# A change to a kernel

A Trainium2 kernel in Tile for eight cores. Each change is traced through the code before it is run; then its result is given, and at the end why.

## The inputs

From the reference program:

~~~python
kernel_name = 'mk_xattn_ffn_d1_seqx_r4_12f050'
~~~

The reference program's inputs, by name, type and shape, before any split over the cores:

~~~text
x: bfloat16 [8, 256, 512]
ctx_2048: bfloat16 [8, 256, 512]
L0_xattn_time_decay: bfloat16 [512]
L0_xattn_time_first: bfloat16 [512]
L0_ffn_gate_kernel: bfloat16 [512, 8]
L0_ffn_wi_0: bfloat16 [8, 512, 512]
L0_ffn_wi_1: bfloat16 [8, 512, 512]
L0_ffn_wo: bfloat16 [8, 512, 512]
~~~

## The kernel

This version passes the check below.

~~~python
import concourse.bass as bass
from concourse import mybir
from concourse.libnrt import PhysicalAddress, get_dma_mask_from_physical, logical_to_physical_core_id
from concourse.masks import make_identity
F32 = mybir.dt.float32
F16 = mybir.dt.float16
BF = mybir.dt.bfloat16
I32 = mybir.dt.int32
ALU = mybir.AluOpType
ACT = mybir.ActivationFunctionType
AX = mybir.AxisListType
ET = mybir.EngineType
EPS = 1e-5
T, C, E = 256, 512, 8
CH = 64
NOV = 7
NCH = E + NOV
def input_shard_spec():
    b = ("core_a", "core_b", "hbm")
    return {"x": (b, None, None), "ctx_2048": (b, None, None)}
def kernel(tc, ins, outs):
    nc = tc.nc
    x, ctx = ins["x"], ins["ctx_2048"]
    td, tf = ins["L0_xattn_time_decay"], ins["L0_xattn_time_first"]
    gate = ins["L0_ffn_gate_kernel"]
    wi0, wi1, wo = ins["L0_ffn_wi_0"], ins["L0_ffn_wi_1"], ins["L0_ffn_wo"]
    out = outs[0]
    V, S, G, PE = nc.vector, nc.scalar, nc.gpsimd, nc.tensor
    with (
        tc.sbuf_pool(name="c", bufs=1) as cp,
        tc.sbuf_pool(name="w", bufs=1) as wp,
        tc.psum_pool(name="acc", bufs=1) as acc,
        tc.psum_pool(name="ps", bufs=2) as ps,
    ):
        mine = [cp.tile([128, 256], BF, name=f"mine{q}") for q in range(4)]
        every = [cp.tile([128, 8, 256], BF, name=f"every{q}") for q in range(4)]
        xs = cp.tile([128, 2, C], BF, name="xs")
        xn = cp.tile([128, 2, C], BF, name="xn")
        x1s = cp.tile([128, 2, C], F32, name="x1s")
        wi = wp.tile([128, E, 2, 4, 512], BF, name="wi")
        wos = wp.tile([128, E, 4, 512], BF, name="wos")
        idf = cp.tile([128, 128], F32, name="idf")
        idb = cp.tile([128, 128], BF, name="idb")
        one = cp.tile([128, 128], BF, name="one")
        tri = cp.tile([128, 128], BF, name="tri")
        io64 = cp.tile([128, 1, CH], BF, name="io64")
        iov = cp.tile([128, NOV * CH], F16, name="iov")
        io7 = cp.tile([1, NOV, 1], F32, name="io7")
        one8 = cp.tile([128, E], F32, name="one8")
        mk = cp.tile([128, 2, E], BF, name="mk")
        cw = cp.tile([128, 2, E], F32, name="cw")
        cwb = cp.tile([128, 2, E], BF, name="cwb")
        def small(shape, name, dt=F32):
            return cp.tile(shape, dt, name=name)
        with tc.manual_schedule():
            with tc.sbuf_pool(name="k", bufs=1) as kp:
                S.preload_act_table_set("natural_log_exp_and_others")
                cs = kp.tile([128, 2, C], BF, name="cs")
                tds, tfs = kp.tile([128, 4], BF, name="tds"), kp.tile([128, 4], BF, name="tfs")
                gs = kp.tile([128, 4, E], BF, name="gs")
                nc.sync.dma_start(out=xs[:, 0, :], in_=x[0, 0:128, :])
                S.dma_start(out=xs[:, 1, :], in_=x[0, 128:256, :])
                nc.sync.dma_start(out=cs[:], in_=ctx[0].rearrange("(i p) c -> p i c", p=128))
                S.dma_start(out=tds[:], in_=td.rearrange("(p j) -> p j", j=4))
                S.dma_start(out=tfs[:], in_=tf.rearrange("(p j) -> p j", j=4))
                nc.sync.dma_start(out=gs[:], in_=gate.rearrange("(p j) e -> p j e", j=4))
                for e in range(E):
                    nc.sync.dma_start(out=wi[:, e, 0], in_=wi0[e].rearrange("(p k) m -> p k m", k=4))
                    nc.sync.dma_start(out=wi[:, e, 1], in_=wi1[e].rearrange("(p k) m -> p k m", k=4))
                for h in range(2):
                    for e in range(E):
                        nc.sync.dma_start(out=wos[:, e, :, 256 * h:256 * h + 256],
                                          in_=wo[e, :, 256 * h:256 * h + 256].rearrange("(p k) m -> p k m", k=4))
                wub = kp.tile([128, 512], BF, name="wub")
                epsc = kp.tile([128, 1], F32, name="epsc")
                V.memset(wub[:], 0.0)
                V.memset(epsc[:], EPS)
                V.memset(one[:], 1.0)
                V.memset(one8[:], 1.0)
                make_identity(nc, idf[:])
                G.memset(tri[:], 1.0)
                G.affine_select(out=tri[:], in_=tri[:], pattern=[[1, 128]], compare_op=ALU.is_ge, fill=0.0, base=0, channel_multiplier=-1)
                V.tensor_copy(idb[:], idf[:])
                aa = kp.tile([128, 4, T + 1], F32, name="aa")
                bb = kp.tile([128, 4, T + 1], F32, name="bb")
                G.memset(bb[:, :, 0], 1e-35)
                def warm(n):
                    wu = ps.tile([128, 512], F32, name="h")
                    for _ in range(n):
                        PE.matmul(wu[:], wub[:, :128], wub[:], start=True, stop=True)
                warm(10)
                kn = kp.tile([128, 2, C], F32, name="kn")
                mv = kp.tile([128, 2, 2], F32, name="mv")
                lv = kp.tile([128, 2], F32, name="lv")
                rs = kp.tile([128, 2], F32, name="rs")
                st = kp.tile([128, 2, 6], F32, name="st")
                for i in range(2):
                    V.bn_stats(st[:, i, :], xs[:, i, :])
                    V.bn_aggr(mv[:, i, :], st[:, i, :])
                    S.activation(lv[:, i:i + 1], mv[:, i, 1:2], ACT.Ln, bias=epsc[:])
                    S.activation(rs[:, i:i + 1], lv[:, i:i + 1], ACT.Exp, scale=-0.5)
                for i in range(2):
                    V.tensor_scalar(kn[:, i, :], xs[:, i, :], mv[:, i, 0:1], rs[:, i:i + 1], ALU.subtract, ALU.mult)
                etd, ew = kp.tile([128, 4], F32, name="etd"), kp.tile([128, 4], F32, name="ew")
                tfc, eu = kp.tile([128, 4], F32, name="tfc"), kp.tile([128, 4], F32, name="eu")
                G.tensor_scalar(tfc[:], tfs[:], 64.0, None, ALU.min)
                S.activation(etd[:], tds[:], ACT.Exp)
                S.activation(eu[:], tfc[:], ACT.Exp)
                S.activation(ew[:], etd[:], ACT.Exp, scale=-1.0)
                deu = kp.tile([128, 4, 128], F32, name="deu")
                for j in range(4):
                    (V if j < 2 else G).tensor_scalar(deu[:, j, :], idf[:], eu[:, j:j + 1], None, ALU.mult)
                vT = kp.tile([128, 4, T], BF, name="vT")
                xT = kp.tile([128, 4, T], BF, name="xT")
                vps = ps.tile([128, 4, T], BF, name="y")
                for j in range(4):
                    for i in range(2):
                        PE.transpose(vps[:, j, 128 * i:128 * i + 128], cs[:, i, j::4], idb[:])
                S.copy(vT[:], vps[:])
                kT = [ps.tile([128, 2, T], F32, name="g") for _ in range(2)]
                for i in range(2):
                    for j in range(4):
                        PE.transpose(kT[j // 2][:, j % 2, 128 * i:128 * i + 128], kn[:, i, j::4], idf[:])
                gm = ps.tile([128, 1, E], F32, name="y")
                for j in range(4):
                    PE.matmul(gm[:, 0, :], one[:], gs[:, j, :], start=(j == 0), stop=(j == 3))
                gc = kp.tile([128, 4, E], F32, name="gc")
                gch = kp.tile([128, 2, 4, E], BF, name="gch")
                V.scalar_tensor_tensor(gc[:], gm[:].to_broadcast([128, 4, E]), -1.0 / C, gs[:], ALU.mult, ALU.add)
                V.tensor_copy(gch[:, 0], gc[:])
                V.tensor_tensor(gch[:, 1], gc[:], gch[:, 0], ALU.subtract)
                G.tensor_scalar(aa[:, :, 0], vT[:, :, 0], 1e-35, None, ALU.mult)
                nm = kp.tile([128, 4], F32, name="nm")
                ek = kp.tile([128, 4, T], F32, name="ek")
                ev = kp.tile([128, 4, T], F32, name="ev")
                yT = kp.tile([128, 4, T], F32, name="yT")
                ld = kp.tile([128, 4, T], F32, name="ld")
                num = kp.tile([128, 4, T], F32, name="num")
                for h in range(2):
                    V.tensor_reduce(nm[:, 2 * h:2 * h + 2], kT[h][:], AX.X, ALU.max, negate=True)
                    for j in (2 * h, 2 * h + 1):
                        S.activation(ek[:, j, :], kT[h][:, j % 2, :], ACT.Exp, bias=nm[:, j:j + 1])
                        G.tensor_tensor(ev[:, j, :], ek[:, j, :], vT[:, j, :], ALU.mult)
                xps = ps.tile([128, 4, T], BF, name="y")
                x1 = [acc.tile([128, C], F32, name=f"x1_{i}") for i in range(2)]
                def scan(dst, src, j):
                    V.tensor_tensor_scan(dst[:, j, 1:], ew[:, j:j + 1].to_broadcast([128, T]), src[:, j, :], 0.0, ALU.mult, ALU.add)
                def den(j):
                    d = ps.tile([128, T], F32, name="h")
                    PE.matmul(d[:], deu[:, j, :], ek[:, j, :], start=True, stop=False)
                    PE.matmul(d[:], idf[:], bb[:, j, :T], start=False, stop=True)
                    S.activation(ld[:, j, :], d[:], ACT.Ln)
                    S.activation(ld[:, j, :], ld[:, j, :], ACT.Exp, scale=-1.0)
                def fin(j):
                    V.scalar_tensor_tensor(num[:, j, :], ev[:, j, :], eu[:, j:j + 1], aa[:, j, :T], ALU.mult, ALU.add)
                    (V if j == 3 else G).tensor_tensor(yT[:, j, :], num[:, j, :], ld[:, j, :], ALU.mult)
                scan(bb, ek, 0)
                scan(bb, ek, 1)
                den(0)
                scan(aa, ev, 0)
                fin(0)
                scan(aa, ev, 1)
                den(1)
                scan(bb, ek, 2)
                fin(1)
                scan(bb, ek, 3)
                for i in range(2):
                    PE.matmul(x1[i][:], idb[:], xs[:, i, :], start=True, stop=False)
                for j in range(4):
                    for i in range(2):
                        PE.transpose(xps[:, j, 128 * i:128 * i + 128], xs[:, i, j::4], idb[:])
                den(2)
                scan(aa, ev, 2)
                den(3)
                S.copy(xT[:], xps[:])
                fin(2)
                scan(aa, ev, 3)
                fin(3)
                lg = [ps.tile([128, E], F32, name="y") for _ in range(2)]
                def addy(j):
                    for i in range(2):
                        PE.matmul(x1[i][:, j::4], yT[:, j, 128 * i:128 * i + 128], idf[:], start=False, stop=(j == 3))
                def lgy(j):
                    for i in range(2):
                        PE.matmul(lg[i][:], yT[:, j, 128 * i:128 * i + 128], gc[:, j, :], start=False, stop=(j == 3))
                for i in range(2):
                    for j in range(4):
                        for h in range(2):
                            PE.matmul(lg[i][:], xT[:, j, 128 * i:128 * i + 128], gch[:, h, j, :], start=(j == 0 and h == 0), stop=False)
                for j in range(3):
                    addy(j)
                    lgy(j)
                warm(2)
                lgy(3)
                addy(3)
                top = small([128, 2, 8], "top")
                for i in range(2):
                    V.max(top[:, i, :], lg[i][:])
                for i in range(2):
                    V.tensor_scalar(mk[:, i, :], lg[i][:], top[:, i, 1:2], None, ALU.is_ge)
                rt = ps.tile([128, 3, E], F32, name="g")
                PE.matmul(rt[:, 0, :], tri[:], mk[:, 0, :], start=True, stop=True)
                PE.matmul(rt[:, 1, :], one[:], mk[:, 0, :], start=True, stop=False)
                PE.matmul(rt[:, 1, :], tri[:], mk[:, 1, :], start=False, stop=True)
                PE.matmul(rt[:, 2, :], one[:], mk[:, 0, :], start=True, stop=False)
                PE.matmul(rt[:, 2, :], one[:], mk[:, 1, :], start=False, stop=True)
                mv2, lv2, rs2, nb2 = small([128, 2, 2], "mv2"), small([128, 2], "lv2"), small([128, 2], "rs2"), small([128, 2], "nb2")
                st2 = small([128, 2, 6], "st2")
                warm(9)
                for i in range(2):
                    V.bn_stats(st2[:, i, :], x1[i][:])
                    V.bn_aggr(mv2[:, i, :], st2[:, i, :])
                    S.activation(lv2[:, i:i + 1], mv2[:, i, 1:2], ACT.Ln, bias=epsc[:])
                    S.activation(rs2[:, i:i + 1], lv2[:, i:i + 1], ACT.Exp, scale=-0.5)
                G.iota(io64[:, 0, :], pattern=[[1, CH]], base=1, channel_multiplier=0, allow_small_or_imprecise_dtypes=True)
                G.iota(iov[:], pattern=[[1, NOV * CH]], base=1, channel_multiplier=0, allow_small_or_imprecise_dtypes=True)
                G.iota(io7[:, :, 0], pattern=[[1, NOV]], base=0, channel_multiplier=0, allow_small_or_imprecise_dtypes=True)
            with tc.sbuf_pool(name="m", bufs=1) as mp, tc.sbuf_pool(name="r", bufs=2) as rp:
                P = mp.tile([128, 2, NCH * CH], BF, name="P")
                Pw = mp.tile([128, 2, NCH * CH], BF, name="Pw")
                CT = mp.tile([128, 8, T], BF, name="CT")
                gT = mp.tile([128, NCH, 4, CH], BF, name="gT")
                pm = small([128, 2, E], "pm", BF)
                V.tensor_tensor(pm[:], rt[:, 0:2, :], mk[:], ALU.mult)
                for i in range(2):
                    V.scalar_tensor_tensor(nb2[:, i:i + 1], mv2[:, i, 0:1], -1.0, rs2[:, i:i + 1], ALU.mult, ALU.mult)
                    S.activation(xn[:, i, :], x1[i][:], ACT.Identity, bias=nb2[:, i:i + 1], scale=rs2[:, i:i + 1])
                    V.tensor_tensor(P[:, i, :E * CH].rearrange("p (e s) -> p e s", e=E), io64[:].to_broadcast([128, E, CH]),
                                    pm[:, i, :].unsqueeze(2).to_broadcast([128, E, CH]), ALU.is_equal)
                nv = small([128, 2], "nv")
                ee = small([128, 2, E], "ee")
                z, rz = small([128, 2], "z"), small([128, 2], "rz")
                V.scalar_tensor_tensor(nv[:], top[:, :, 0], -1.0, rs2[:], ALU.mult, ALU.mult)
                for i in range(2):
                    S.activation(ee[:, i, :], lg[i][:], ACT.Exp, bias=nv[:, i:i + 1], scale=rs2[:, i:i + 1])
                dum = small([128, 2], "dum")
                S.activation(dum[:], ee[:, :, 0], ACT.Silu)
                xg = {}
                def gather(b):
                    n = min(256, NCH * CH - 256 * b)
                    t = mp.tile([128, 4, 256], BF, name="xg", bufs=3)
                    xg[b] = t
                    for kp_ in range(2):
                        g = ps.tile([128, 2, 256], F32, name="g")
                        for kk in range(2):
                            for i in range(2):
                                PE.matmul(g[:, kk, :n], xn[:, i, 2 * kp_ + kk::4], P[:, i, 256 * b:256 * b + n], start=(i == 0), stop=(i == 1))
                        if kp_ == 0 and b:
                            S.copy(t[:, 0:2, :n], g[:, :, :n])
                        else:
                            V.tensor_copy(t[:, 2 * kp_:2 * kp_ + 2, :n], g[:, :, :n])
                gather(0)
                gather(1)
                wic = {}
                def s1(c):
                    h = ps.tile([128, 2, 4, CH], F32, name="h")
                    xc = xg[c // 4][:, :, CH * (c % 4):CH * (c % 4) + CH]
                    for u in range(2):
                        w = wi[:, c, u] if c < E else wic[c, u][:]
                        for m in range(4):
                            for k in range(4):
                                PE.matmul(h[:, u, m, :], w[:, k, m::4], xc[:, k, :], start=(k == 0), stop=(k == 3))
                    s = rp.tile([128, 4, CH], BF, name="s")
                    S.activation(s[:], h[:, 0], ACT.Silu)
                    V.tensor_tensor(gT[:, c], h[:, 1], s[:], ALU.mult)
                def ovw(c):
                    for u in range(2):
                        late = c >= NCH - 2
                        t = mp.tile([128, 4, 512], BF, name=f"wic{c}{u}" if late else "wic", bufs=1 if late else 4)
                        wic[c, u] = t
                        (G if late else V).tensor_copy(t[:], wi[:, bass.ds(regs[c - E], 1), u].rearrange("p o k m -> p (o k) m"))
                s1(0)
                n1, n2, nch, inc = (small([128, E], n) for n in ("n1", "n2", "nch", "inc"))
                V.tensor_scalar(n1[:], rt[:, 2, :], CH + 0.5, None, ALU.is_gt)
                V.scalar_tensor_tensor(n2[:], rt[:, 2, :], 2 * CH + 0.5, n1[:], ALU.is_gt, ALU.add)
                V.scalar_tensor_tensor(nch[:], rt[:, 2, :], 3 * CH + 0.5, n2[:], ALU.is_gt, ALU.add)
                V.tensor_tensor_scan(inc[:], one8[:], nch[:], 0.0, ALU.mult, ALU.add)
                off, t1, sv, tv = small([128, E], "off"), small([128, 2, E], "t1"), small([128, 2, E], "sv"), small([128, 2, 8], "tv")
                V.tensor_tensor(off[:], inc[:], nch[:], ALU.subtract)
                V.tensor_scalar(off[:], off[:], float(CH), -float(CH), ALU.mult, ALU.add)
                for i in range(2):
                    V.tensor_tensor(t1[:, i, :], pm[:, i, :], off[:], ALU.add)
                V.scalar_tensor_tensor(sv[:], pm[:], CH + 0.5, t1[:], ALU.is_gt, ALU.mult)
                for i in range(2):
                    V.max(tv[:, i, :], sv[:, i, :])
                s1(1)
                for i in range(2):
                    V.scalar_tensor_tensor(ee[:, i, :], ee[:, i, :], 1.0, mk[:, i, :], ALU.mult, ALU.mult, accum_out=z[:, i:i + 1])
                V.reciprocal(rz[:], z[:])
                for i in range(2):
                    V.tensor_scalar(cw[:, i, :], ee[:, i, :], rz[:, i:i + 1], None, ALU.mult)
                V.tensor_copy(cwb[:], cw[:])
                ws = small([128, 2, 2], "ws")
                wj = small([128, E], "wj")
                for i in range(2):
                    for r in range(2):
                        V.scalar_tensor_tensor(wj[:], sv[:, i, :], tv[:, i, r:r + 1], cw[:, i, :], ALU.is_equal, ALU.mult, accum_out=ws[:, i, r:r + 1])
                pt = mp.tile([128, 2, NOV * CH], BF, name="pt")
                def pov(i):
                    o = slice(E * CH, NCH * CH)
                    V.tensor_scalar(pt[:, 0, :], iov[:], tv[:, i, 0:1], None, ALU.is_equal)
                    V.tensor_scalar(pt[:, 1, :], iov[:], tv[:, i, 1:2], None, ALU.is_equal)
                    V.tensor_tensor(P[:, i, o], pt[:, 0, :], pt[:, 1, :], ALU.add)
                def pwov(i):
                    o = slice(E * CH, NCH * CH)
                    V.tensor_scalar(pt[:, 0, :], iov[:], tv[:, i, 0:1], ws[:, i, 0:1], ALU.is_equal, ALU.mult)
                    V.tensor_scalar(pt[:, 1, :], iov[:], tv[:, i, 1:2], ws[:, i, 1:2], ALU.is_equal, ALU.mult)
                    V.tensor_tensor(Pw[:, i, o], pt[:, 0, :], pt[:, 1, :], ALU.add)
                for i in range(2):
                    G.tensor_tensor(Pw[:, i, :E * CH].rearrange("p (e s) -> p e s", e=E), P[:, i, :E * CH].rearrange("p (e s) -> p e s", e=E),
                                    cwb[:, i, :].unsqueeze(2).to_broadcast([128, E, CH]), ALU.mult)
                pov(0)
                s1(2)
                pov(1)
                s1(3)
                cmp_ = small([1, NOV, E], "cmp")
                eid, eidi = small([1, NOV], "eid"), small([1, NOV], "eidi", I32)
                V.tensor_tensor(cmp_[:], inc[0:1, :].unsqueeze(1).to_broadcast([1, NOV, E]), io7[:].to_broadcast([1, NOV, E]), ALU.is_le)
                V.tensor_reduce(eid[:], cmp_[:], AX.X, ALU.add)
                V.tensor_scalar(eidi[:], eid[:], float(E - 1), None, ALU.min)
                pwov(0)
                gather(2)
                for i in range(2):
                    S.copy(x1s[:, i, :], x1[i][:])
                s1(4)
                pwov(1)
                regs = nc.values_load_multi_w_load_instructions(
                    eidi[0:1, :], engines=[ET.DVE, ET.Pool], min_val=0, max_val=E - 1, skip_runtime_bounds_check_because="a count of at most 8, cut to 7")[1]
                gather(3)
                s1(5)
                for b2 in range(2):
                    pp = ps.tile([128, 4, T], BF, name="y")
                    for b in range(4):
                        blk = 4 * b2 + b
                        n = min(128, NCH * CH - 128 * blk)
                        for i in range(2):
                            PE.transpose(pp[:n, b, 128 * i:128 * i + 128], Pw[:, i, 128 * blk:128 * blk + n], idb[:])
                    if b2 == 0:
                        S.copy(CT[:, 0:4], pp[:])
                    else:
                        S.copy(CT[:, 4:7], pp[:, 0:3])
                        S.copy(CT[:64, 7], pp[:64, 3])
                s1(6)
                ovw(E)
                ovw(NCH - 2)
                ovw(NCH - 1)
                s1(7)
                for c in range(E, NCH):
                    if c + 1 < NCH - 2:
                        ovw(c + 1)
                    s1(c)
                fo, ysb, woc = [None] * 2, [None] * 2, {}
                def owo(h, c):
                    t = mp.tile([128, 4, 256], BF, name=f"woc{c}")
                    woc[h, c] = t
                    V.tensor_copy(t[:], wos[:, bass.ds(regs[c - E], 1), :, 256 * h:256 * h + 256].rearrange("p o k m -> p (o k) m"))
                def s2(h, q2):
                    y = ps.tile([128, 2, 256], F32, name="y")
                    for q in (2 * q2, 2 * q2 + 1):
                        for k in range(4):
                            for a in range(2):
                                c = 2 * q + a
                                if c < NCH:
                                    w = wos[:, c, k, 256 * h:256 * h + 256] if c < E else woc[h, c][:, k, :]
                                    PE.matmul(y[64 * a:64 * a + 64, q % 2, :], gT[:, c, k, :], w, start=(k == 0), stop=(k == 3), tile_position=(0, 64 * a))
                    d = ysb[h][:, 2 * q2:2 * q2 + 2, :]
                    if q2 < 3:
                        (S.copy if q2 % 2 else V.tensor_copy)(d, y[:])
                    else:
                        S.copy(d[:, 0, :], y[:, 0, :])
                        V.tensor_copy(d[:64, 1, :], y[:64, 1, :])
                def comb(h):
                    for i in range(2):
                        for q in range(8):
                            n = 128 if q < 7 else 64
                            PE.matmul(fo[h][:, i, :], CT[:n, q, 128 * i:128 * i + 128], ysb[h][:n, q, :], start=(q == 0), stop=(q == 7))
                        V.tensor_tensor(mine[2 * h + i][:], fo[h][:, i, :], x1s[:, i, 256 * h:256 * h + 256], ALU.add)
                for h in range(2):
                    fo[h] = acc.tile([128, 2, 256], F32, name=f"x1_{h}")
                    ysb[h] = mp.tile([128, 8, 256], BF, name="ysb", bufs=2)
                for c in range(E, NCH):
                    owo(0, c)
                for q2 in range(4):
                    s2(0, q2)
                for c in range(E, NCH):
                    owo(1, c)
                s2(1, 0)
                comb(0)
                for q2 in range(1, 4):
                    s2(1, q2)
                comb(1)
        with tc.collective(replica_groups=[list(range(8))], shared_outs=[e[:] for e in every], sems=4) as cc:
            for arm in tc.SwitchCoreId([ET.Pool], n=128):
                base = arm.logical - arm.logical % 8
                rank = arm.logical % 8
                dst = logical_to_physical_core_id(base, arm.node_id_4, trn_type="TRN2")
                pa = PhysicalAddress.from_phys(dst)
                mask = get_dma_mask_from_physical(arm.pa.phys, dst)
                if rank:
                    for q in range(4):
                        cc.remote_dma(every[q][:, rank], mine[q][:], remote_sem=cc.sems[q], pid=pa.pnc, routing_id=pa.rid, dma_engine_mask=mask)
                else:
                    cc.wait_entry_barrier(synchronizes=[every[0][:]])
                    for q in range(4):
                        total = sum(
                            get_dma_mask_from_physical(logical_to_physical_core_id(base + r, arm.node_id_4, trn_type="TRN2"), dst).bit_count()
                            for r in range(1, 8)
                        )
                        cc.wait_inc(cc.sems[q], total, acquire=[every[q][:]])
        pid = nc.sync.partition_id()
        with tc.If(pid == 0):
            for q in range(4):
                h, i = q // 2, q % 2
                o = out[:, 128 * i:128 * i + 128, 256 * h:256 * h + 256]
                nc.sync.dma_start(out=o[0], in_=mine[q][:])
                nc.sync.dma_start(out=o[1:].rearrange("b p f -> p b f"), in_=every[q][:, 1:, :])
~~~

## The check

Each version is built for the chip and then run in the instruction-level simulator with its race detector on. The run must end, and the outputs must be finite and agree with the reference within bounds. A version can fail by a data race, a semaphore race, a deadlock, NaN or inf, wrong values, a read of memory that it has not written, or a refusal by the build. The simulator fills memory that was never written with NaN and refuses most reads of bytes that still belong to an earlier tile. Tile gives a tile its slot at its first write; tiles of one tag take their slots in the order in which the code first writes them, while other ready work may be reordered; a deadlock over slots is found when the kernel is built.

## Change 1, to the kernel above

~~~diff
--- before.py
+++ after.py
@@ -71,7 +71,7 @@
                     for e in range(E):
                         nc.sync.dma_start(out=wos[:, e, :, 256 * h:256 * h + 256],
                                           in_=wo[e, :, 256 * h:256 * h + 256].rearrange("(p k) m -> p k m", k=4))
-                wub = kp.tile([128, 512], BF, name="wub")
+                wub = cp.tile([128, 512], BF, name="wub")
                 epsc = kp.tile([128, 1], F32, name="epsc")
                 V.memset(wub[:], 0.0)
                 V.memset(epsc[:], EPS)
@@ -157,6 +157,10 @@
                 scan(bb, ek, 0)
                 scan(bb, ek, 1)
                 den(0)
+                for j in range(4):
+                    for i in range(2):
+                        PE.transpose(xps[:, j, 128 * i:128 * i + 128], xs[:, i, j::4], idb[:])
+                S.copy(xT[:], xps[:])
                 scan(aa, ev, 0)
                 fin(0)
                 scan(aa, ev, 1)
@@ -166,13 +170,9 @@
                 scan(bb, ek, 3)
                 for i in range(2):
                     PE.matmul(x1[i][:], idb[:], xs[:, i, :], start=True, stop=False)
-                for j in range(4):
-                    for i in range(2):
-                        PE.transpose(xps[:, j, 128 * i:128 * i + 128], xs[:, i, j::4], idb[:])
                 den(2)
                 scan(aa, ev, 2)
                 den(3)
-                S.copy(xT[:], xps[:])
                 fin(2)
                 scan(aa, ev, 3)
                 fin(3)
@@ -190,7 +190,6 @@
                 for j in range(3):
                     addy(j)
                     lgy(j)
-                warm(2)
                 lgy(3)
                 addy(3)
                 top = small([128, 2, 8], "top")
~~~

### Trace

1. Hunk 1: `wub` ([128, 512] BF, 1024 B per partition) moves from `kp` to `cp`. Hunk 2: eight transposes into `xps` (PSUM tag "y") and `S.copy(xT[:], xps[:])` now sit between `den(0)` and `scan(aa, ev, 0)`. Hunk 3: the same lines leave their old place. Hunk 4: `warm(2)`, one tile of PSUM tag "h", goes.

2. Does the name `wub` still have a writer before its readers? `V.memset(wub[:], 0.0)` stands before `warm(10)`, and `warm(9)` reads later. Same name, dtype and shape, so the matmul operands stay legal.

3. What lifetime does the move give? `kp` closes before `mp` and `rp` open, so its bytes are reused there. `cp` is open for the whole kernel. The `kp` phase needs about 42 KB, far less than `mp`, so the later phase sets the peak, and it now grows by 1024 B. That peak needs adding.

4. Fixed part, bytes per partition. `wp`: `wi` 8·2·4·512·2 = 65536, `wos` 8·4·512·2 = 32768, together 98304.
`cp`, large tiles: `mine` 2048, `every` 16384, `xs` 2048, `xn` 2048, `x1s` 4096 = 26624; `idf` 512, `idb`/`one`/`tri` 768, `io64` 128, `iov` 896 = 28928; `io7`, `one8`, `mk`, `cw`, `cwb` 192 = 29120.
`cp`, small tiles padded to 32 B: `top` 64, `mv2`/`lv2`/`rs2`/`nb2` 128, `st2` 64, `pm` 32, `nv` 32, `ee` 64, `z`/`rz`/`dum` 96, `n1`/`n2`/`nch`/`inc` 128, `off` 32, `t1`/`sv`/`tv` 192, `ws` 32, `wj` 32, `cmp` 224, `eid`/`eidi` 64 = 1184. `cp` was 30304 and becomes 31328.

5. Late part. `mp`: `P` and `Pw` 2·960·2 = 3840 each, 7680; `CT` 4096; `gT` 15·4·64·2 = 7680; `xg` 3·2048 = 6144; `wic` 4·4096 = 16384; `wic130`, `wic131`, `wic140`, `wic141` 16384; `pt` 1792; `woc8` to `woc14` 7·2048 = 14336; `ysb` 2·4096 = 8192. Sum 82688. `rp`: `s` 2·512 = 1024.

6. Total before: 30304 + 98304 + 82688 + 1024 = 212320. After: 213344. The Trainium skill's SBUF page gives 224 KiB active per partition less 16 KiB of DMA-descriptor scratch, about 208 KiB, which is 212992. The old total leaves 672 B; the new one is 352 B over.

7. Could padding account for the excess? Unpadded, the small tiles and `io7` save 228 B: 213116, still 124 B over. Do distinct tags share slots? Without `offset=`, only tiles of one tag share them; each `woc{c}` and late `wic{c}{u}` has its own name, and `cp` has `bufs=1`. The excess remains.

8. Does the hoisted `xps` starve tag "y"? First writes run `vps`, `gm`, `xps`, `lg[0]`, `lg[1]` over two slots. `S.copy(vT[:], vps[:])` frees the first slot, and it is issued well before the new transposes. `gm` is read by the `gc` instruction, also earlier. `lg[0]` takes the slot of `gm`, and `lg[1]` waits for `S.copy(xT[:], xps[:])`, now earlier still. No cycle of slots arises.

9. Does the moved `S.copy` wait on something behind it? On ScalarE it follows the two activations of `den(0)`; on TensorE the transposes follow the `den(0)` matmuls and read only `xs` and `idb`, both written long before. `xT` is allocated beside `vT`, and is read only by the later `lg` matmuls. Shapes are unchanged: BF into BF, 4·256·2 = 2048 B, one bank.

10. Does removing `warm(2)` remove a needed wait? Its tile was written and never read; `den(3)` is the preceding user of "h" and `warm(9)` the next. `lgy(3)` and `addy(3)` depend on `yT`, which `fin(3)` writes. No data depended on it.

11. The reordering and the dropped warm-up look harmless. The space total exceeds the usable partition by 352 B on every schedule, and it is met at allocation, ahead of any run. The remaining doubt is whether the builder's limit is exactly 212992 B, since the page calls it approximate. Forecast: the build refuses the kernel for lack of SBUF.

Verdict before the run: the build refuses it (chance of passing: 10 in 100).

### Result

The version was refused by the build.

~~~text
ValueError: Not enough space for pool "r" with 1 kb per partition, max_allocated=0 in MemoryType.SB. There was 0.5 kb per partition left
Pool allocated at kernel.py:250
~~~

## Trying a fix

Step 6 found this fault. Its total leaves 672 B before pool "r" needs 1024 B; the message says 0.5 kb and 1 kb. `wub` in `cp` set it off. Moving `idf`, `one` and `tri`, last used under `kp`, returns exactly 1024 B and keeps every changed line.

~~~diff
--- before.py
+++ after.py
@@ -40,8 +40,5 @@
         wi = wp.tile([128, E, 2, 4, 512], BF, name="wi")
         wos = wp.tile([128, E, 4, 512], BF, name="wos")
-        idf = cp.tile([128, 128], F32, name="idf")
         idb = cp.tile([128, 128], BF, name="idb")
-        one = cp.tile([128, 128], BF, name="one")
-        tri = cp.tile([128, 128], BF, name="tri")
         io64 = cp.tile([128, 1, CH], BF, name="io64")
         iov = cp.tile([128, NOV * CH], F16, name="iov")
@@ -73,4 +70,7 @@
                                           in_=wo[e, :, 256 * h:256 * h + 256].rearrange("(p k) m -> p k m", k=4))
                 wub = cp.tile([128, 512], BF, name="wub")
+                idf = kp.tile([128, 128], F32, name="idf")
+                one = kp.tile([128, 128], BF, name="one")
+                tri = kp.tile([128, 128], BF, name="tri")
                 epsc = kp.tile([128, 1], F32, name="epsc")
                 V.memset(wub[:], 0.0)
~~~

The three tiles take 512 + 256 + 256 B, so `cp` returns to its size in the passing kernel and `kp` does too. The new risk is reuse of their bytes by `mp`, but their last readers, `addy(3)` and the `rt` matmuls, precede `warm(9)`, the last reader of the old occupant `wub`. A fault in the hoisted transposes could have been hidden by the refusal; steps 8 and 9 find no cycle. Chance of passing: 92 in 100.

The patched version passed the check.

The pass confirms that the build now finds room for every pool, and that the hoisted transposes, the early `S.copy` and the dropped `warm(2)` pass the check together; none was tested alone, and the patched version was not run on a chip. The patch cures the fault for the check, adds no wait by hand and gives up no part of the change. Returning `wub` to `kp` would also free 1024 B, since each `warm` call stands under `kp`.

## Why change 1 failed

A pool must fit in what the pools open beside it leave; the message gives that rule, and the Trainium skill's SBUF page gives the size. Before the change `wub` lay in `kp`, which closes before `mp` and `rp` open, so its bytes were free again when the later phase needed them. A tile in `cp` keeps its bytes to the end.

On a chip. The build refuses this version, so no program exists and nothing reaches a chip.

The trace in hindsight. The forecast was right, and by the right cause. Steps 3 to 6 decided it: the lifetime of `cp` against `kp`, then a byte sum that ends above 212992. Step 11's doubt about the exact limit is settled only as far as the refusal goes: the message's 0.5 kb left, against 672 B by the count, may be rounding or some 160 B not counted, and the runs do not show which. The refused build could not test steps 8 to 10, on the moved transposes and the dropped `warm(2)`. The patched version keeps both, so its pass supports those steps.

To carry over. When a tile moves from a pool that closes early to one open to the end, add its bytes to the fullest later phase and compare with the usable SBUF per partition, even if the tile is only 1 KiB.
